# A change to a kernel

A Trainium2 kernel in Tile for eight cores. Each change is traced through the code before it is run; then its result is given, and at the end why.

## The inputs

From the reference program:

~~~python
kernel_name = 'mk_seq_postln_d1_jaxref_r8_7fd003'
~~~

The reference program's inputs, by name, type and shape, before any split over the cores:

~~~text
L0_attn_x: bfloat16 [8, 256, 128]
L0_ffn_wqkv: bfloat16 [2, 128, 1536]
L0_ffn_q_scale: bfloat16 [2, 64]
L0_ffn_k_scale: bfloat16 [2, 64]
L0_ffn_wo: bfloat16 [2, 512, 128]
L0_ffn_ln_g: bfloat16 [2, 128]
L0_ffn_ln_b: bfloat16 [2, 128]
L0_ffn_w1: bfloat16 [2, 128, 682]
L0_ffn_b1: bfloat16 [2, 682]
L0_ffn_w2: bfloat16 [2, 341, 128]
L0_ffn_b2: bfloat16 [2, 128]
~~~

## The kernel

This version passes the check below.

~~~python
import math
from contextlib import ExitStack
import ml_dtypes
import numpy as np
import concourse.bass as bass
from concourse import mybir
F32 = mybir.dt.float32
BF = mybir.dt.bfloat16
ALU = mybir.AluOpType
ACT = mybir.ActivationFunctionType
AX = mybir.AxisListType
NEG = -1.0e30
LN_EPS = 1e-5
SS_SCALE = float(2.0**20)
R_BACK = float(2.0**10)
R_CLIP = 1e12 / R_BACK
LN_EXP_SET = "natural_log_exp_and_others"
GELU_SET = "gelu_and_others"
CT1 = 136
def input_shard_spec():
    return {"L0_attn_x": (("core_a", "core_b", "hbm"), None, None)}
def _consts():
    p = np.arange(128)
    ident = np.eye(128, dtype=np.float32)
    m0 = np.where((p[None, :] <= p[:, None]) & (p[:, None] - p[None, :] <= 64), 0.0, NEG)
    m1 = np.full((128, 128), NEG)
    for q in range(64):
        for c in range(64):
            if c <= q:
                m1[q, c] = 0.0
                m1[64 + q, 64 + c] = 0.0
            if c >= q:
                m1[q, 64 + c] = 0.0
                m1[64 + q, c] = 0.0
    cen = ident - 1.0 / 128.0
    ones_mean = np.full((128, 128), 1.0 / 128.0)
    mask4 = np.zeros((128, 4))
    mask4[p, (p // 8) % 4] = 1.0
    ind = np.zeros((128, 2))
    ind[:64, 0] = 1.0
    ind[64:, 1] = 1.0
    one = np.ones((128, 2))
    pack = [ident, mask4, ind, one, m0, m0.T, m1, m1.T, cen, ones_mean, 2 * ident]
    names = ["ident", "mask4", "ind", "one", "m0", "mt0", "m1", "mt1", "cen", "mean", "two"]
    offs, o = {}, 0
    for n, a in zip(names, pack):
        offs[n] = (o, a.shape[1])
        o += a.shape[1]
    arr = np.concatenate(pack, axis=1).astype(ml_dtypes.bfloat16)
    n = 256
    dh = 64
    half = np.arange(0, dh, 2, dtype=np.float64)
    inv = 1.0 / 10000.0 ** (half / dh)
    t = np.arange(n, dtype=np.float64)
    fr = t[:, None] * inv[None, :]
    base = (half + 0.4 * dh) / (1.4 * dh)
    sc = base[None, :] ** ((t - n // 2) / 32.0)[:, None]
    cos, sin = np.cos(fr), np.sin(fr)
    tab = np.zeros((2, 128, 2, 2, 64))
    for s, f in ((0, sc * 8.0), (1, 1.0 / sc)):
        f = f * R_BACK
        c2 = np.concatenate([cos * f, cos * f], axis=1)
        s2 = np.concatenate([sin * f, -sin * f], axis=1)
        tab[:, :, 0, s, :] = c2.reshape(2, 128, 64)
        tab[:, :, 1, s, :] = s2.reshape(2, 128, 64)
    tab = tab.transpose(1, 0, 2, 3, 4).reshape(128, 512).astype(np.float32)
    return arr, offs, tab
def kernel(tc, ins, outs):
    nc = tc.nc
    E = mybir.EngineType
    with ExitStack() as st:
        sb = st.enter_context(tc.tile_pool(name="sb", bufs=1))
        wk = st.enter_context(tc.tile_pool(name="wk", bufs=2))
        ps = st.enter_context(tc.tile_pool(name="ps", bufs=8, space=bass.MemoryType.PSUM))
        st.enter_context(tc.manual_schedule(engines={E.PE, E.Activation, E.DVE, E.Pool, E.SP}))
        _body(tc, nc, sb, wk, ps, ins, outs)
def _body(tc, nc, sb, wk, ps, ins, outs):
    x_in = ins["L0_attn_x"]
    wqkv_in, wo_in = ins["L0_ffn_wqkv"], ins["L0_ffn_wo"]
    w1_in, w2_in = ins["L0_ffn_w1"], ins["L0_ffn_w2"]
    carr, offs, tabarr = _consts()
    cdram = nc.inline_tensor(carr, name="consts_bf")
    tdram = nc.inline_tensor(tabarr, name="rope_tab")
    def bank(shape, dt=F32):
        return ps.tile(shape, dt, name="bank")
    V, S, G, T = nc.vector, nc.scalar, nc.gpsimd, nc.tensor
    mm = T.matmul
    acc = dict(start=False, stop=True, skip_group_check=True)
    ct1 = sb.tile([128, CT1], BF, name="ct1")
    ct2 = sb.tile([128, carr.shape[1] - CT1], BF, name="ct2")
    xt = sb.tile([128, 2, 128], BF, name="xt")
    nc.scalar.dma_start(out=ct1[:], in_=cdram[:, 0:CT1])
    nc.sync.dma_start(out=xt[:], in_=x_in[0].rearrange("(p two) d -> p two d", two=2))
    S.preload_act_table_set(LN_EXP_SET)
    def C(n):
        o, w = offs[n]
        return ct1[:, o : o + w] if o < CT1 else ct2[:, o - CT1 : o - CT1 + w]
    ident = C("ident")
    W, WO, W1, W2 = [], [], [], []
    for l in range(2):
        W.append(sb.tile([128, 3, 8, 64], BF, name=f"wqkv{l}"))
        WO.append(sb.tile([128, 4, 128], BF, name=f"wo{l}"))
        W1.append(sb.tile([128, 2, 384], BF, name=f"w1_{l}"))
        W2.append(sb.tile([128, 3, 128], BF, name=f"w2_{l}"))
    tabf = sb.tile([128, 512], F32, name="tabf")
    qsk = sb.tile([128, 2, 2, 64], BF, name="qsk")
    lnr = sb.tile([4, 128], BF, name="lnr")
    b1r = sb.tile([1, 2, 2, 384], BF, name="b1r")
    b2r = sb.tile([1, 2, 128], BF, name="b2r")
    onesz = sb.tile([1, 257], BF, name="onesz")
    xv = sb.tile([128, 16, 9], BF, name="xv")
    H = [sb.tile([128, 257], BF, name=f"h{l}") for l in range(2)]
    OT = [sb.tile([128, 4, 257], BF, name=f"ot{l}") for l in range(2)]
    U = [sb.tile([128, 3, 257], BF, name=f"u{l}") for l in range(2)]
    epst = sb.tile([128, 1], F32, name="epst")
    V.memset(epst[:], LN_EPS)
    mhalf = sb.tile([128, 1], F32, name="mhalf")
    V.memset(mhalf[:], -0.5)
    G.memset(xv[:], 1.0)
    G.memset(onesz[:], 1.0)
    G.memset(onesz[:, 0:1], 0.0)
    G.memset(H[0][:, 0:1], 0.0)
    G.memset(b1r[:, :, :, 341:384], 0.0)
    for l in range(2):
        G.memset(W1[l][:, :, 341:384], 0.0)
        G.memset(W2[l][:, 2, :], 0.0)
        G.memset(OT[l][:, :, 0:1], 0.0)
        G.memset(U[l][:, :, 0:1], 0.0)
    nc.sync.dma_start(out=tabf[:], in_=tdram[:, :])
    for s, nm in ((0, "L0_ffn_q_scale"), (1, "L0_ffn_k_scale")):
        nc.sync.dma_start(out=qsk[:, :, s, :], in_=ins[nm][:, :].unsqueeze(0).to_broadcast([128, 2, 64]))
    nc.sync.dma_start(out=W[0][:].rearrange("p s h d -> p (s h d)"), in_=wqkv_in[0])
    nc.sync.dma_start(out=ct2[:], in_=cdram[:, CT1:])
    for l in range(2):
        if l:
            nc.sync.dma_start(out=W[l][:].rearrange("p s h d -> p (s h d)"), in_=wqkv_in[l])
        for g in range(2):
            nc.sync.dma_start(
                out=WO[l][64 * g : 64 * g + 64, :, :],
                in_=wo_in[l, 256 * g : 256 * g + 256, :].rearrange("(i d) m -> d i m", d=64),
            )
        nc.sync.dma_start(out=W1[l][:, :, 0:341], in_=w1_in[l].rearrange("p (s c) -> p s c", s=2))
        if not l:
            nc.sync.dma_start(out=lnr[0:2, :], in_=ins["L0_ffn_ln_g"][:, :])
            nc.sync.dma_start(out=lnr[2:4, :], in_=ins["L0_ffn_ln_b"][:, :])
            nc.sync.dma_start(
                out=b1r[:, :, :, 0:341], in_=ins["L0_ffn_b1"][:, :].rearrange("l (s c) -> l s c", s=2).unsqueeze(0)
            )
            nc.sync.dma_start(out=b2r[:], in_=ins["L0_ffn_b2"][:, :].unsqueeze(0))
        nc.sync.dma_start(out=W2[l][:, 0:2, :], in_=w2_in[l, 0:256, :].rearrange("(c p) m -> p c m", p=128))
        nc.sync.dma_start(out=W2[l][0:85, 2, :], in_=w2_in[l, 256:341, :])
    def ln_tok(src_ap, out_ap, tag):
        stt = wk.tile([128, 6], F32, name="bst_" + tag)
        V.bn_stats(stt[:], src_ap)
        mv = wk.tile([128, 2], F32, name="bmv_" + tag)
        V.bn_aggr(mv[:], stt[:])
        r = wk.tile([128, 1], F32, name="rs_" + tag)
        if tag == "z":
            ve = wk.tile([128, 1], F32, name="ve_" + tag)
            G.tensor_tensor(ve[:], mv[:, 1:2], epst[:], op=ALU.add)
            G.tensor_tensor(r[:], ve[:], mhalf[:], op=ALU.pow)
        else:
            lv = wk.tile([128, 1], F32, name="lv_" + tag)
            S.activation(lv[:], mv[:, 1:2], ACT.Ln, bias=epst[:])
            S.activation(r[:], lv[:], ACT.Exp, scale=-0.5)
        V.tensor_scalar(out_ap, src_ap, mv[:, 0:1], r[:], op0=ALU.subtract, op1=ALU.mult)
    x0 = sb.tile([128, 2, 128], BF, name="x0")
    xTs = sb.tile([128, 128], BF, name="xTs")
    xm4 = sb.tile([128, 4, 128], BF, name="xm4")
    pxT = [bank([128, 128]), bank([128, 128])]
    for b in pxT:
        mm(b[:], xt[:, 0, :], ident, start=True, stop=True)
    S.activation(xTs[:], pxT[0][:], ACT.Copy)
    V.tensor_tensor(
        xm4[:],
        pxT[1][:].unsqueeze(1).to_broadcast([128, 4, 128]),
        C("mask4").unsqueeze(2).to_broadcast([128, 4, 128]),
        op=ALU.mult,
    )
    S.activation(xv[:, :, 0:8], xt[:, 0, :].rearrange("p (h e) -> p h e", h=16), ACT.Copy)
    sc0 = 1.0 / math.sqrt(8.0)
    negm0 = sb.tile([128, 16], BF, name="negm0")
    P0 = sb.tile([128, 16, 64], BF, name="P0")
    sbk = []
    for rg in range(4):
        b = bank([128, 4, 64])
        sbk.append(b)
        r = slice(32 * rg, 32 * rg + 32)
        for sg in range(2):
            c = slice(64 * sg, 64 * sg + 64)
            mm(b[c, :, :], xTs[r, c], xm4[r, :, c], start=True, stop=True, tile_position=(32 * rg, 64 * sg))
    po = bank([128, 16, 9])
    for rg in range(4):
        V.tensor_reduce(negm0[:, 4 * rg : 4 * rg + 4], sbk[rg][:], axis=AX.X, op=ALU.max, negate=True)
    ln_tok(xt[:, 1, :], x0[:, 1, :], "a")
    def s0_max(rg):
        for sg in range(2):
            c = slice(64 * sg, 64 * sg + 64)
            for j in range(4):
                k = 4 * rg + j
                mm(sbk[rg][c, j, :], negm0[c, k : k + 1].to_broadcast([64, 64]), ident[c, c], **acc)
        S.activation(P0[:, 4 * rg : 4 * rg + 4, :], sbk[rg][:], ACT.Exp, scale=sc0)
    def s0_pv(rg):
        for h in range(4 * rg, 4 * rg + 4):
            for sg in range(2):
                c = slice(64 * sg, 64 * sg + 64)
                mm(po[c, h, :], P0[c, h, :], xv[c, h, :], start=True, stop=True)
    s0_max(0)
    s0_max(1)
    for rg in range(4):
        if rg + 2 < 4:
            s0_max(rg + 2)
        s0_pv(rg)
    rd0 = sb.tile([128, 16], F32, name="rd0")
    V.reciprocal(rd0[:], po[:, :, 8])
    a0 = sb.tile([128, 16, 8], F32, name="a0")
    V.tensor_tensor(a0[:], po[:, :, 0:8], rd0[:].unsqueeze(2).to_broadcast([128, 16, 8]), op=ALU.mult)
    r0 = sb.tile([128, 128], F32, name="r0")
    V.tensor_tensor(r0[:], a0[:].rearrange("p h e -> p (h e)"), xt[:, 0, :], op=ALU.add)
    ln_tok(r0[:], x0[:, 0, :], "b")
    X0T = sb.tile([128, 256], BF, name="X0T")
    pT0 = [bank([128, 2, 128]), bank([128, 2, 128])]
    for b in pT0:
        for par in (1, 0):
            mm(b[:, par, :], x0[:, par, :], ident, start=True, stop=True)
    pv = [b[:].rearrange("p r i -> p i r") for b in pT0]
    S.activation(H[0][0:64, 0:256].rearrange("p (i r) -> p i r", r=2), pv[0][0:64], ACT.Copy)
    V.tensor_copy(H[0][64:128, 1:257].rearrange("p (i r) -> p i r", r=2), pv[1][64:128])
    S.activation(X0T[:].rearrange("p (i r) -> p i r", r=2), pv[0], ACT.Copy)
    lnc = sb.tile([128, 4], F32, name="lnc")
    lbc = sb.tile([128, 2], BF, name="lbc")
    tab, WOC = [None] * 2, [None] * 2
    def prep_tab(l):
        tb = sb.tile([128, 2, 2, 8, 64], BF, name=f"tab{l}")
        tab[l] = tb
        for t in range(2):
            for ab in range(2):
                o = 128 * (2 * t + ab)
                G.tensor_tensor(
                    tb[:, t, ab].rearrange("p (i s) d -> p i (s d)", s=2),
                    tabf[:, o : o + 128].unsqueeze(1).to_broadcast([128, 4, 128]),
                    qsk[:, l, :, :].rearrange("p s d -> p (s d)").unsqueeze(1).to_broadcast([128, 4, 128]),
                    op=ALU.mult,
                )
    def prep_ln():
        plc = bank([128, 4])
        mm(plc[:], lnr[:], ident[0:4, 0:4], start=True, stop=True)
        V.tensor_copy(lnc[:], plc[:])
        V.tensor_copy(lbc[:], plc[:, 2:4])
    def prep_wo(l):
        rs = sb.tile([128, 8], F32, name=f"wors{l}")
        V.tensor_reduce(rs[:], WO[l][:].rearrange("p i (f m) -> p (i f) m", f=2), axis=AX.X, op=ALU.add)
        V.tensor_scalar(rs[:], rs[:], -1.0 / 128.0, None, op0=ALU.mult)
        woc = sb.tile([128, 4, 2, 128], BF, name=f"woc{l}")
        rsv = rs[:].rearrange("p (i f) -> p i f", f=2)
        for f in range(2):
            same = slice(64 * f, 64 * f + 64)
            other = slice(64 - 64 * f, 128 - 64 * f)
            sbc = rsv[:, :, f : f + 1].to_broadcast([128, 4, 64])
            G.tensor_tensor(woc[:, :, f, same], WO[l][:, :, same], sbc, op=ALU.add)
            G.tensor_copy(woc[:, :, f, other], sbc)
        WOC[l] = woc
    QK, VT = {}, {}
    def attention(l, t):
        Hl, Wl, tb = H[l], W[l], tab[l]
        c0 = 128 * t
        hT = Hl[:, c0 : c0 + 128]
        AB = wk.tile([128, 2, 4, 2, 2, 64], BF, name="AB")
        sqs, pqks = [], []
        for g in range(2):
            pqT = bank([128, 4, 128])
            for c in range(4):
                s, h = c % 2, 4 * g + 2 * (c // 2)
                mm(pqT[:, c, :], Wl[:, s, h : h + 2, :].rearrange("p h d -> p (h d)"), hT, start=True, stop=True)
            sq = wk.tile([128, 4, 128], BF, name=f"sq{g}")
            S.activation(sq[:], pqT[:], ACT.Square)
            sqs.append(sq)
        yield
        pss = bank([128, 16])
        for g in range(2):
            pqk = bank([128, 8, 64])
            mm(
                pqk[:].rearrange("p (h s) d -> p h s d", s=2),
                hT,
                Wl[:, 0:2, 4 * g : 4 * g + 4, :].rearrange("p s h d -> p h s d"),
                start=True,
                stop=True,
            )
            for c in range(4):
                k = 8 * g + 4 * (c // 2) + c % 2
                mm(pss[:, k : k + 3 : 2], sqs[g][:, c, :], C("ind"), start=True, stop=True)
            lns = wk.tile([128, 8], F32, name="lns")
            S.activation(lns[:], pss[:, 8 * g : 8 * g + 8], ACT.Ln, scale=SS_SCALE)
            rr = wk.tile([128, 8], F32, name="rr")
            S.activation(rr[:], lns[:], ACT.Exp, scale=-0.5)
            qn = wk.tile([128, 8, 64], BF, name="qn")
            V.scalar_tensor_tensor(
                qn[:], rr[:].unsqueeze(2).to_broadcast([128, 8, 64]), R_CLIP, pqk[:], op0=ALU.min, op1=ALU.mult
            )
            A = AB[:, 0, :, :, g, :].rearrange("p i s d -> p (i s) d")
            B = AB[:, 1, :, :, g, :].rearrange("p i s (f e) -> p (i s) f e", f=2)
            V.tensor_tensor(A, qn[:], tb[:, t, 0], op=ALU.mult)
            for f in range(2):
                es, eo = slice(32 * f, 32 * f + 32), 1 - f
                V.tensor_tensor(B[:, :, eo, :], qn[:, :, es], tb[:, t, 1, :, es], op=ALU.mult)
            yield
        pvv = bank([128, 512])
        mm(pvv[:], hT, Wl[:, 2, :, :], start=True, stop=True)
        v = wk.tile([128, 8, 64], BF, name=f"v{t}")
        S.activation(v[:].rearrange("p h d -> p (h d)"), pvv[:], ACT.Copy)
        VT[t] = v
        if t == 1:
            pvm = bank([128, 512])
            mm(pvm[0:64, :], Hl[:, 128:192], Wl[:, 2, :, :], start=True, stop=True)
            mm(pvm[64:128, :], Hl[:, 64:128], Wl[:, 2, :, :], start=True, stop=True)
            vm = wk.tile([128, 8, 64], BF, name="vmix")
            S.activation(vm[:].rearrange("p h d -> p (h d)"), pvm[:], ACT.Copy)
        yield
        qk = wk.tile([128, 4, 2, 128], BF, name=f"qk{t}")
        QK[t] = qk
        for hf in range(2):
            pr = bank([128, 2, 2, 128])
            for ii in range(2):
                i = 2 * hf + ii
                for s in range(2):
                    mm(pr[:, ii, s, :], AB[:, 0, i, s].rearrange("p g d -> p (g d)"), ident, start=True, stop=False)
                    mm(pr[:, ii, s, :], AB[:, 1, i, s].rearrange("p g d -> p (g d)"), ident, start=False, stop=True)
            S.activation(qk[:, 2 * hf : 2 * hf + 2, :, :], pr[:], ACT.Copy)
        yield
        k0 = QK[0]
        mS, mT = (C("m0"), C("mt0")) if t == 0 else (C("m1"), C("mt1"))
        negm = wk.tile([128, 8], BF, name="negm")
        pSs = []
        for g in range(2):
            pS = bank([128, 4, 128])
            mm(pS[:], ident, mS.unsqueeze(1).to_broadcast([128, 4, 128]), start=True, stop=True)
            pSs.append(pS)
        for g in range(2):
            gr = slice(64 * g, 64 * g + 64)
            pS = pSs[g]
            for i in range(4):
                if t == 0:
                    mm(pS[:, i, :], qk[gr, i, 0, :], qk[gr, i, 1, :], **acc)
                else:
                    mm(pS[:, i, 0:64], qk[gr, i, 0, :], qk[gr, i, 1, 0:64], **acc)
                    mm(pS[0:64, i, 64:128], qk[gr, i, 0, 0:64], k0[gr, i, 1, 64:128], **acc)
                    mm(pS[64:128, i, 64:128], qk[gr, i, 0, 64:128], qk[gr, i, 1, 64:128], **acc)
            V.tensor_reduce(negm[:, 4 * g : 4 * g + 4], pS[:], axis=AX.X, op=ALU.max, negate=True)
        pSTs = []
        for g in range(2):
            pST = bank([128, 4, 128])
            mm(pST[:], ident, mT.unsqueeze(1).to_broadcast([128, 4, 128]), start=True, stop=True)
            pSTs.append(pST)
        for g in range(2):
            gr = slice(64 * g, 64 * g + 64)
            pST = pSTs[g]
            for i in range(4):
                if t == 0:
                    mm(pST[:, i, :], qk[gr, i, 1, :], qk[gr, i, 0, :], **acc)
                else:
                    mm(pST[0:64, i, :], qk[gr, i, 1, 0:64], qk[gr, i, 0, :], **acc)
                    mm(pST[64:128, i, 0:64], k0[gr, i, 1, 64:128], qk[gr, i, 0, 0:64], **acc)
                    mm(pST[64:128, i, 64:128], qk[gr, i, 1, 64:128], qk[gr, i, 0, 64:128], **acc)
        yield
        PT = []
        for g in range(2):
            for i in range(4):
                k = 4 * g + i
                mm(pSTs[g][:, i, :], negm[:, k : k + 1].to_broadcast([128, 128]), ident, **acc)
            pt = wk.tile([128, 4, 128], BF, name=f"pt{g}")
            S.activation(pt[:], pSTs[g][:], ACT.Exp)
            PT.append(pt)
        yield
        pd = bank([128, 8])
        pn = bank([128, 4, 128])
        for g in range(2):
            gr = slice(64 * g, 64 * g + 64)
            for i in range(4):
                mm(pd[:, 4 * g + i : 4 * g + i + 1], PT[g][:, i, :], C("one")[:, 0:1], start=True, stop=True)
            for i in range(4):
                h = 4 * g + i
                if t == 0:
                    mm(pn[gr, i, :], v[:, h, :], PT[g][:, i, :], start=True, stop=True)
                else:
                    mm(pn[gr, i, 0:64], vm[:, h, :], PT[g][:, i, 0:64], start=True, stop=True)
                    mm(pn[gr, i, 64:128], v[:, h, :], PT[g][:, i, 64:128], start=True, stop=True)
        rd = wk.tile([128, 8], BF, name="rd")
        with nc.allow_low_precision(reason="softmax denominators multiply bf16 values"):
            V.reciprocal(rd[:], pd[:])
        nsb = wk.tile([128, 4, 128], BF, name="nsb")
        S.activation(nsb[:], pn[:], ACT.Copy)
        pR = bank([128, 4, 128])
        for g in range(2):
            for i in range(4):
                k = 4 * g + i
                mm(pR[64 * g : 64 * g + 64, i, :], rd[:, k : k + 1].to_broadcast([128, 64]), ident, start=True, stop=True)
        V.tensor_tensor(OT[l][:, :, 1 + c0 : 129 + c0], nsb[:], pR[:], op=ALU.mult)
        yield
    PGA = {}
    def ffn_bias(l, t):
        pg = bank([128, 3, 128])
        pa = bank([128, 3, 128])
        for pp, s in ((pg, 1), (pa, 0)):
            for c in range(3):
                cs = slice(128 * c, 128 * c + 128)
                mm(pp[:, c, :], b1r[0:1, l, s, cs], onesz[0:1, 1:129], start=(c == 0), stop=True, skip_group_check=True)
                mm(pp[:, c, :], W1[l][:, s, cs], lbc[:, l : l + 1].to_broadcast([128, 128]), **acc)
        PGA[t] = pg, pa
    def ffn_a(l, t):
        c0 = 128 * t
        ph = bank([128, 128])
        mm(ph[:], C("cen"), H[l][:, c0 : c0 + 128], start=True, stop=False)
        for f in range(2):
            o = c0 + 1 - f
            for i in range(4):
                mm(ph[:], WOC[l][:, i, f, :], OT[l][:, i, o : o + 128], start=False, stop=(f == 1 and i == 3))
        sq = wk.tile([128, 128], BF, name="hsq")
        S.activation(sq[:], ph[:], ACT.Square)
        pvr = bank([128, 128])
        mm(pvr[:], C("mean"), sq[:], start=True, stop=True)
        lv = wk.tile([128, 128], F32, name="hlv")
        S.activation(lv[:], pvr[:], ACT.Ln, bias=epst[:])
        r = wk.tile([128, 128], F32, name="hrs")
        S.activation(r[:], lv[:], ACT.Exp, scale=-0.5)
        hn = wk.tile([128, 128], BF, name="hn")
        V.scalar_tensor_tensor(hn[:], ph[:], lnc[:, l : l + 1], r[:], op0=ALU.mult, op1=ALU.mult)
        yield
        pg, pa = PGA[t]
        for pp, s in ((pg, 1), (pa, 0)):
            for c in range(3):
                mm(pp[:, c, :], W1[l][:, s, 128 * c : 128 * c + 128], hn[:], **acc)
    def ffn_b(l, t):
        pg, pa = PGA[t]
        c0 = 128 * t
        gl = wk.tile([128, 3, 128], BF, name="gl")
        S.activation(gl[:], pg[:], ACT.Gelu)
        V.tensor_tensor(U[l][:, :, 1 + c0 : 129 + c0], pa[:], gl[:], op=ALU.mult)
    def next_h(l, t):
        c0 = 128 * t
        ph = bank([128, 128])
        mm(ph[:], ident, H[l][:, c0 : c0 + 128], start=True, stop=True)
        for f in range(2):
            rows = slice(64 * f, 64 * f + 64)
            o = c0 + 1 - f
            mm(ph[rows, :], b2r[0:1, l, rows], onesz[0:1, o : o + 128], **acc)
            for i in range(4):
                mm(ph[rows, :], WO[l][:, i, rows], OT[l][:, i, o : o + 128], **acc)
            for c in range(3):
                mm(ph[rows, :], W2[l][:, c, rows], U[l][:, c, o : o + 128], **acc)
        V.tensor_copy(H[l + 1][:, c0 : c0 + 128], ph[:])
    mine = sb.tile([128, 2, 128], BF, name="mine")
    def final_a(t):
        c = slice(1 + 128 * t, 129 + 128 * t)
        pz = bank([128, 128])
        mm(pz[:], X0T[:, 128 * t : 128 * t + 128], C("two"), start=True, stop=False)
        for l in range(2):
            mm(pz[:], onesz[0:1, 1:129], b2r[0:1, l, :], start=False, stop=False)
            for i in range(4):
                mm(pz[:], OT[l][:, i, c], WO[l][:, i, :], start=False, stop=False)
        for k in range(3):
            mm(pz[:], U[0][:, k, c], W2[0][:, k, :], start=False, stop=False)
        return pz
    def final_b(t, pz):
        c = slice(1 + 128 * t, 129 + 128 * t)
        for k in range(3):
            mm(pz[:], U[1][:, k, c], W2[1][:, k, :], start=False, stop=(k == 2))
        ln_tok(pz[:], mine[:, t, :], "z")
    def interleave(a, b, skew):
        ga, gb = [a, b]
        n = 0
        da = db = False
        while not (da and db):
            if not da:
                da = next(ga, "end") == "end"
            if n >= skew and not db:
                db = next(gb, "end") == "end"
            n += 1
    prep_tab(0)
    prep_wo(0)
    prep_tab(1)
    prep_wo(1)
    prep_ln()
    for l in range(2):
        interleave(attention(l, 0), attention(l, 1), 2)
        fa = [ffn_a(l, t) for t in range(2)]
        for t in range(2):
            ffn_bias(l, t)
            next(fa[t])
        S.preload_act_table_set(GELU_SET)
        for t in range(2):
            next(fa[t], None)
            ffn_b(l, t)
        if l == 0:
            S.preload_act_table_set(LN_EXP_SET)
            for t in range(2):
                next_h(l, t)
        else:
            pz = [final_a(t) for t in range(2)]
            for t in range(2):
                final_b(t, pz[t])
    every = sb.tile([128, 8, 2, 128], BF, name="every")
    with tc.collective(replica_groups=[list(range(8))], shared_outs=[every[:]], sems=1) as cc:
        (recv,) = cc.sems
        cc.remote_dma_broadcast_einops(
            every[:].rearrange("p r t d -> p r (t d)"),
            mine[:].rearrange("p t d -> p (t d)"),
            remote_sem=recv,
            repeat="R p f -> S p R f",
        )
        cc.wait_inc(recv, 16, acquire=[every[:]])
    o = outs[0]
    for t in range(2):
        eng = nc.sync if t == 0 else nc.scalar
        eng.dma_start(
            out=o[:, 128 * t : 128 * t + 128, :].rearrange("r p d -> p r d"),
            in_=every[:, :, t, :],
        )
~~~

## The check

Each version is built for the chip and then run in the instruction-level simulator with its race detector on. The run must end, and the outputs must be finite and agree with the reference within bounds. A version can fail by a data race, a semaphore race, a deadlock, NaN or inf, wrong values, a read of memory that it has not written, or a refusal by the build. The simulator fills memory that was never written with NaN and refuses most reads of bytes that still belong to an earlier tile. Tile gives a tile its slot at its first write; tiles of one tag take their slots in the order in which the code first writes them, while other ready work may be reordered; a deadlock over slots is found when the kernel is built.

## Change 1, to the kernel above

~~~diff
--- before.py
+++ after.py
@@ -40,8 +40,8 @@
     ind[:64, 0] = 1.0
     ind[64:, 1] = 1.0
     one = np.ones((128, 2))
-    pack = [ident, mask4, ind, one, m0, m0.T, m1, m1.T, cen, ones_mean, 2 * ident]
-    names = ["ident", "mask4", "ind", "one", "m0", "mt0", "m1", "mt1", "cen", "mean", "two"]
+    pack = [ident, mask4, ind, one, m0, m0.T, m1, m1.T, cen, ones_mean]
+    names = ["ident", "mask4", "ind", "one", "m0", "mt0", "m1", "mt1", "cen", "mean"]
     offs, o = {}, 0
     for n, a in zip(names, pack):
         offs[n] = (o, a.shape[1])
@@ -106,8 +106,9 @@
     qsk = sb.tile([128, 2, 2, 64], BF, name="qsk")
     lnr = sb.tile([4, 128], BF, name="lnr")
     b1r = sb.tile([1, 2, 2, 384], BF, name="b1r")
-    b2r = sb.tile([1, 2, 128], BF, name="b2r")
-    onesz = sb.tile([1, 257], BF, name="onesz")
+    b2r = sb.tile([2, 2, 128], BF, name="b2r")
+    b2f = sb.tile([1, 128], BF, name="b2f")
+    onesz = sb.tile([2, 257], BF, name="onesz")
     xv = sb.tile([128, 16, 9], BF, name="xv")
     H = [sb.tile([128, 257], BF, name=f"h{l}") for l in range(2)]
     OT = [sb.tile([128, 4, 257], BF, name=f"ot{l}") for l in range(2)]
@@ -119,7 +120,10 @@
     G.memset(xv[:], 1.0)
     G.memset(onesz[:], 1.0)
     G.memset(onesz[:, 0:1], 0.0)
+    G.memset(onesz[0:1, 0:1], 1.0)
+    G.memset(b2r[:], 0.0)
     G.memset(H[0][:, 0:1], 0.0)
+    G.memset(H[0][0:64, 256:257], 0.0)
     G.memset(b1r[:, :, :, 341:384], 0.0)
     for l in range(2):
         G.memset(W1[l][:, :, 341:384], 0.0)
@@ -146,7 +150,10 @@
             nc.sync.dma_start(
                 out=b1r[:, :, :, 0:341], in_=ins["L0_ffn_b1"][:, :].rearrange("l (s c) -> l s c", s=2).unsqueeze(0)
             )
-            nc.sync.dma_start(out=b2r[:], in_=ins["L0_ffn_b2"][:, :].unsqueeze(0))
+            for f in range(2):
+                fs = slice(64 * f, 64 * f + 64)
+                nc.sync.dma_start(out=b2r[f : f + 1, :, fs], in_=ins["L0_ffn_b2"][:, fs].unsqueeze(0))
+            nc.sync.dma_start(out=b2f[:], in_=ins["L0_ffn_b2"][1:2, :])
         nc.sync.dma_start(out=W2[l][:, 0:2, :], in_=w2_in[l, 0:256, :].rearrange("(c p) m -> p c m", p=128))
         nc.sync.dma_start(out=W2[l][0:85, 2, :], in_=w2_in[l, 256:341, :])
     def ln_tok(src_ap, out_ap, tag):
@@ -164,6 +171,12 @@
             S.activation(lv[:], mv[:, 1:2], ACT.Ln, bias=epst[:])
             S.activation(r[:], lv[:], ACT.Exp, scale=-0.5)
         V.tensor_scalar(out_ap, src_ap, mv[:, 0:1], r[:], op0=ALU.subtract, op1=ALU.mult)
+    RS = [None, None]
+    def prep_rs(l):
+        rs = sb.tile([128, 8], F32, name=f"wors{l}")
+        V.tensor_reduce(rs[:], WO[l][:].rearrange("p i (f m) -> p (i f) m", f=2), axis=AX.X, op=ALU.add)
+        V.tensor_scalar(rs[:], rs[:], -1.0 / 128.0, None, op0=ALU.mult)
+        RS[l] = rs
     x0 = sb.tile([128, 2, 128], BF, name="x0")
     xTs = sb.tile([128, 128], BF, name="xTs")
     xm4 = sb.tile([128, 4, 128], BF, name="xm4")
@@ -192,7 +205,6 @@
     po = bank([128, 16, 9])
     for rg in range(4):
         V.tensor_reduce(negm0[:, 4 * rg : 4 * rg + 4], sbk[rg][:], axis=AX.X, op=ALU.max, negate=True)
-    ln_tok(xt[:, 1, :], x0[:, 1, :], "a")
     def s0_max(rg):
         for sg in range(2):
             c = slice(64 * sg, 64 * sg + 64)
@@ -211,6 +223,8 @@
         if rg + 2 < 4:
             s0_max(rg + 2)
         s0_pv(rg)
+    ln_tok(xt[:, 1, :], x0[:, 1, :], "a")
+    prep_rs(0)
     rd0 = sb.tile([128, 16], F32, name="rd0")
     V.reciprocal(rd0[:], po[:, :, 8])
     a0 = sb.tile([128, 16, 8], F32, name="a0")
@@ -218,7 +232,6 @@
     r0 = sb.tile([128, 128], F32, name="r0")
     V.tensor_tensor(r0[:], a0[:].rearrange("p h e -> p (h e)"), xt[:, 0, :], op=ALU.add)
     ln_tok(r0[:], x0[:, 0, :], "b")
-    X0T = sb.tile([128, 256], BF, name="X0T")
     pT0 = [bank([128, 2, 128]), bank([128, 2, 128])]
     for b in pT0:
         for par in (1, 0):
@@ -226,10 +239,9 @@
     pv = [b[:].rearrange("p r i -> p i r") for b in pT0]
     S.activation(H[0][0:64, 0:256].rearrange("p (i r) -> p i r", r=2), pv[0][0:64], ACT.Copy)
     V.tensor_copy(H[0][64:128, 1:257].rearrange("p (i r) -> p i r", r=2), pv[1][64:128])
-    S.activation(X0T[:].rearrange("p (i r) -> p i r", r=2), pv[0], ACT.Copy)
     lnc = sb.tile([128, 4], F32, name="lnc")
     lbc = sb.tile([128, 2], BF, name="lbc")
-    tab, WOC = [None] * 2, [None] * 2
+    tab, WOC, B1C = [None] * 2, [None] * 2, [None] * 2
     def prep_tab(l):
         tb = sb.tile([128, 2, 2, 8, 64], BF, name=f"tab{l}")
         tab[l] = tb
@@ -248,11 +260,8 @@
         V.tensor_copy(lnc[:], plc[:])
         V.tensor_copy(lbc[:], plc[:, 2:4])
     def prep_wo(l):
-        rs = sb.tile([128, 8], F32, name=f"wors{l}")
-        V.tensor_reduce(rs[:], WO[l][:].rearrange("p i (f m) -> p (i f) m", f=2), axis=AX.X, op=ALU.add)
-        V.tensor_scalar(rs[:], rs[:], -1.0 / 128.0, None, op0=ALU.mult)
         woc = sb.tile([128, 4, 2, 128], BF, name=f"woc{l}")
-        rsv = rs[:].rearrange("p (i f) -> p i f", f=2)
+        rsv = RS[l][:].rearrange("p (i f) -> p i f", f=2)
         for f in range(2):
             same = slice(64 * f, 64 * f + 64)
             other = slice(64 - 64 * f, 128 - 64 * f)
@@ -260,6 +269,17 @@
             G.tensor_tensor(woc[:, :, f, same], WO[l][:, :, same], sbc, op=ALU.add)
             G.tensor_copy(woc[:, :, f, other], sbc)
         WOC[l] = woc
+    def prep_bias(l):
+        pb = bank([128, 6])
+        for s in range(2):
+            for c in range(3):
+                k = 3 * s + c
+                cs = slice(128 * c, 128 * c + 128)
+                mm(pb[:, k : k + 1], b1r[0:1, l, s, cs], onesz[0:1, 1:2], start=(k == 0), stop=True, skip_group_check=True)
+                mm(pb[:, k : k + 1], W1[l][:, s, cs], lbc[:, l : l + 1], **acc)
+        b1c = sb.tile([128, 6], BF, name=f"b1c{l}")
+        V.tensor_copy(b1c[:], pb[:])
+        B1C[l] = b1c
     QK, VT = {}, {}
     def attention(l, t):
         Hl, Wl, tb = H[l], W[l], tab[l]
@@ -335,32 +355,33 @@
             pS = bank([128, 4, 128])
             mm(pS[:], ident, mS.unsqueeze(1).to_broadcast([128, 4, 128]), start=True, stop=True)
             pSs.append(pS)
-        for g in range(2):
-            gr = slice(64 * g, 64 * g + 64)
+        grs = [slice(0, 64), slice(64, 128)]
+        for i in range(4):
+            for g, gr in enumerate(grs):
+                mm(pSs[g][:, i, 0:64], qk[gr, i, 0, :], qk[gr, i, 1, 0:64], **acc)
+            for g, gr in enumerate(grs):
+                if t == 1:
+                    mm(pSs[g][0:64, i, 64:128], qk[gr, i, 0, 0:64], k0[gr, i, 1, 64:128], **acc)
+                mm(pSs[g][64:128, i, 64:128], qk[gr, i, 0, 64:128], qk[gr, i, 1, 64:128], **acc)
+        for g in range(2):
             pS = pSs[g]
-            for i in range(4):
-                if t == 0:
-                    mm(pS[:, i, :], qk[gr, i, 0, :], qk[gr, i, 1, :], **acc)
-                else:
-                    mm(pS[:, i, 0:64], qk[gr, i, 0, :], qk[gr, i, 1, 0:64], **acc)
-                    mm(pS[0:64, i, 64:128], qk[gr, i, 0, 0:64], k0[gr, i, 1, 64:128], **acc)
-                    mm(pS[64:128, i, 64:128], qk[gr, i, 0, 64:128], qk[gr, i, 1, 64:128], **acc)
             V.tensor_reduce(negm[:, 4 * g : 4 * g + 4], pS[:], axis=AX.X, op=ALU.max, negate=True)
         pSTs = []
         for g in range(2):
             pST = bank([128, 4, 128])
             mm(pST[:], ident, mT.unsqueeze(1).to_broadcast([128, 4, 128]), start=True, stop=True)
             pSTs.append(pST)
-        for g in range(2):
-            gr = slice(64 * g, 64 * g + 64)
-            pST = pSTs[g]
-            for i in range(4):
-                if t == 0:
-                    mm(pST[:, i, :], qk[gr, i, 1, :], qk[gr, i, 0, :], **acc)
-                else:
-                    mm(pST[0:64, i, :], qk[gr, i, 1, 0:64], qk[gr, i, 0, :], **acc)
-                    mm(pST[64:128, i, 0:64], k0[gr, i, 1, 64:128], qk[gr, i, 0, 0:64], **acc)
-                    mm(pST[64:128, i, 64:128], qk[gr, i, 1, 64:128], qk[gr, i, 0, 64:128], **acc)
+        for i in range(4):
+            if t == 0:
+                for g, gr in enumerate(grs):
+                    mm(pSTs[g][0:64, i, :], qk[gr, i, 1, 0:64], qk[gr, i, 0, :], **acc)
+                    mm(pSTs[g][64:128, i, 64:128], qk[gr, i, 1, 64:128], qk[gr, i, 0, 64:128], **acc)
+            else:
+                for g, gr in enumerate(grs):
+                    mm(pSTs[g][0:64, i, :], qk[gr, i, 1, 0:64], qk[gr, i, 0, :], **acc)
+                    mm(pSTs[g][64:128, i, 0:64], k0[gr, i, 1, 64:128], qk[gr, i, 0, 0:64], **acc)
+                for g, gr in enumerate(grs):
+                    mm(pSTs[g][64:128, i, 64:128], qk[gr, i, 1, 64:128], qk[gr, i, 0, 64:128], **acc)
         yield
         PT = []
         for g in range(2):
@@ -374,15 +395,18 @@
         pd = bank([128, 8])
         pn = bank([128, 4, 128])
         for g in range(2):
-            gr = slice(64 * g, 64 * g + 64)
             for i in range(4):
                 mm(pd[:, 4 * g + i : 4 * g + i + 1], PT[g][:, i, :], C("one")[:, 0:1], start=True, stop=True)
-            for i in range(4):
+        for i in range(4):
+            for g, gr in enumerate(grs):
                 h = 4 * g + i
                 if t == 0:
                     mm(pn[gr, i, :], v[:, h, :], PT[g][:, i, :], start=True, stop=True)
                 else:
                     mm(pn[gr, i, 0:64], vm[:, h, :], PT[g][:, i, 0:64], start=True, stop=True)
+            if t == 1:
+                for g, gr in enumerate(grs):
+                    h = 4 * g + i
                     mm(pn[gr, i, 64:128], v[:, h, :], PT[g][:, i, 64:128], start=True, stop=True)
         rd = wk.tile([128, 8], BF, name="rd")
         with nc.allow_low_precision(reason="softmax denominators multiply bf16 values"):
@@ -390,22 +414,13 @@
         nsb = wk.tile([128, 4, 128], BF, name="nsb")
         S.activation(nsb[:], pn[:], ACT.Copy)
         pR = bank([128, 4, 128])
-        for g in range(2):
-            for i in range(4):
+        for i in range(4):
+            for g in range(2):
                 k = 4 * g + i
                 mm(pR[64 * g : 64 * g + 64, i, :], rd[:, k : k + 1].to_broadcast([128, 64]), ident, start=True, stop=True)
         V.tensor_tensor(OT[l][:, :, 1 + c0 : 129 + c0], nsb[:], pR[:], op=ALU.mult)
         yield
     PGA = {}
-    def ffn_bias(l, t):
-        pg = bank([128, 3, 128])
-        pa = bank([128, 3, 128])
-        for pp, s in ((pg, 1), (pa, 0)):
-            for c in range(3):
-                cs = slice(128 * c, 128 * c + 128)
-                mm(pp[:, c, :], b1r[0:1, l, s, cs], onesz[0:1, 1:129], start=(c == 0), stop=True, skip_group_check=True)
-                mm(pp[:, c, :], W1[l][:, s, cs], lbc[:, l : l + 1].to_broadcast([128, 128]), **acc)
-        PGA[t] = pg, pa
     def ffn_a(l, t):
         c0 = 128 * t
         ph = bank([128, 128])
@@ -418,6 +433,11 @@
         S.activation(sq[:], ph[:], ACT.Square)
         pvr = bank([128, 128])
         mm(pvr[:], C("mean"), sq[:], start=True, stop=True)
+        pg = bank([128, 3, 128])
+        pa = bank([128, 3, 128])
+        for pp, s in ((pg, 1), (pa, 0)):
+            mm(pp[:], ident, B1C[l][:, 3 * s : 3 * s + 3].unsqueeze(2).to_broadcast([128, 3, 128]), start=True, stop=True)
+        PGA[t] = pg, pa
         lv = wk.tile([128, 128], F32, name="hlv")
         S.activation(lv[:], pvr[:], ACT.Ln, bias=epst[:])
         r = wk.tile([128, 128], F32, name="hrs")
@@ -425,79 +445,82 @@
         hn = wk.tile([128, 128], BF, name="hn")
         V.scalar_tensor_tensor(hn[:], ph[:], lnc[:, l : l + 1], r[:], op0=ALU.mult, op1=ALU.mult)
         yield
-        pg, pa = PGA[t]
         for pp, s in ((pg, 1), (pa, 0)):
             for c in range(3):
                 mm(pp[:, c, :], W1[l][:, s, 128 * c : 128 * c + 128], hn[:], **acc)
-    def ffn_b(l, t):
-        pg, pa = PGA[t]
-        c0 = 128 * t
         gl = wk.tile([128, 3, 128], BF, name="gl")
         S.activation(gl[:], pg[:], ACT.Gelu)
         V.tensor_tensor(U[l][:, :, 1 + c0 : 129 + c0], pa[:], gl[:], op=ALU.mult)
-    def next_h(l, t):
+    def next_a(l, t):
         c0 = 128 * t
-        ph = bank([128, 128])
-        mm(ph[:], ident, H[l][:, c0 : c0 + 128], start=True, stop=True)
-        for f in range(2):
-            rows = slice(64 * f, 64 * f + 64)
-            o = c0 + 1 - f
-            mm(ph[rows, :], b2r[0:1, l, rows], onesz[0:1, o : o + 128], **acc)
-            for i in range(4):
-                mm(ph[rows, :], WO[l][:, i, rows], OT[l][:, i, o : o + 128], **acc)
-            for c in range(3):
-                mm(ph[rows, :], W2[l][:, c, rows], U[l][:, c, o : o + 128], **acc)
-        V.tensor_copy(H[l + 1][:, c0 : c0 + 128], ph[:])
+        n = 128 + t
+        ph = bank([128, 129])
+        mm(ph[:, 0:n], ident, H[l][:, c0 : c0 + n], start=True, stop=True)
+        mm(ph[:, 0:n], b2r[:, l, :], onesz[:, c0 : c0 + n], **acc)
+        for i in range(4):
+            for f in range(2):
+                rows = slice(64 * f, 64 * f + 64)
+                o = c0 + 1 - f
+                m = 128 + t * f
+                mm(ph[rows, 0:m], WO[l][:, i, rows], OT[l][:, i, o : o + m], **acc)
+        return ph
+    def next_b(l, t, ph):
+        c0 = 128 * t
+        n = 128 + t
+        for c in range(3):
+            for f in range(2):
+                rows = slice(64 * f, 64 * f + 64)
+                o = c0 + 1 - f
+                m = 128 + t * f
+                mm(ph[rows, 0:m], W2[l][:, c, rows], U[l][:, c, o : o + m], **acc)
+        V.tensor_copy(H[l + 1][:, c0 : c0 + n], ph[:, 0:n])
     mine = sb.tile([128, 2, 128], BF, name="mine")
     def final_a(t):
         c = slice(1 + 128 * t, 129 + 128 * t)
         pz = bank([128, 128])
-        mm(pz[:], X0T[:, 128 * t : 128 * t + 128], C("two"), start=True, stop=False)
-        for l in range(2):
-            mm(pz[:], onesz[0:1, 1:129], b2r[0:1, l, :], start=False, stop=False)
-            for i in range(4):
-                mm(pz[:], OT[l][:, i, c], WO[l][:, i, :], start=False, stop=False)
-        for k in range(3):
-            mm(pz[:], U[0][:, k, c], W2[0][:, k, :], start=False, stop=False)
+        mm(pz[:], onesz[0:1, 1:129], b2f[:], start=True, stop=True)
+        for hh in H:
+            mm(pz[:], hh[0:64, 128 * t : 128 * t + 128], ident[0:64, :], **acc)
+        for hh in H:
+            mm(pz[:], hh[64:128, c], ident[64:128, :], **acc)
+        for i in range(4):
+            mm(pz[:], OT[1][:, i, c], WO[1][:, i, :], **acc)
         return pz
     def final_b(t, pz):
         c = slice(1 + 128 * t, 129 + 128 * t)
         for k in range(3):
-            mm(pz[:], U[1][:, k, c], W2[1][:, k, :], start=False, stop=(k == 2))
+            mm(pz[:], U[1][:, k, c], W2[1][:, k, :], **acc)
         ln_tok(pz[:], mine[:, t, :], "z")
-    def interleave(a, b, skew):
-        ga, gb = [a, b]
-        n = 0
-        da = db = False
-        while not (da and db):
-            if not da:
-                da = next(ga, "end") == "end"
-            if n >= skew and not db:
-                db = next(gb, "end") == "end"
-            n += 1
     prep_tab(0)
+    prep_ln()
     prep_wo(0)
-    prep_tab(1)
-    prep_wo(1)
-    prep_ln()
     for l in range(2):
-        interleave(attention(l, 0), attention(l, 1), 2)
-        fa = [ffn_a(l, t) for t in range(2)]
-        for t in range(2):
-            ffn_bias(l, t)
-            next(fa[t])
+        ga = [attention(l, 0), attention(l, 1)]
+        fa = [ffn_a(l, 0), ffn_a(l, 1)]
+        for t in (0, 0, 0, 1, 0, 1, 0, 1, 0, 1, 0, 1):
+            next(ga[t])
+        if l == 0:
+            prep_rs(1)
+            prep_bias(0)
+            prep_tab(1)
+            prep_wo(1)
+        for t in (0, 1, 1):
+            next(ga[t])
+        next(fa[0])
+        next(ga[1])
+        next(fa[1])
         S.preload_act_table_set(GELU_SET)
+        nx = [next_a(l, t) if l == 0 else final_a(t) for t in range(2)]
         for t in range(2):
             next(fa[t], None)
-            ffn_b(l, t)
         if l == 0:
             S.preload_act_table_set(LN_EXP_SET)
             for t in range(2):
-                next_h(l, t)
+                next_b(l, t, nx[t])
+            prep_bias(1)
         else:
-            pz = [final_a(t) for t in range(2)]
             for t in range(2):
-                final_b(t, pz[t])
+                final_b(t, nx[t])
     every = sb.tile([128, 8, 2, 128], BF, name="every")
     with tc.collective(replica_groups=[list(range(8))], shared_outs=[every[:]], sems=1) as cc:
         (recv,) = cc.sems
~~~

### Trace

1. Hunks in order.
 - Constants: "two" is dropped, so `carr` and `ct2` narrow by 128 columns.
 - `b2r` becomes [2,2,128], `b2f` [1,128] is new, `onesz` becomes [2,257].
 - Memsets are added on `onesz[0:1, 0:1]`, `b2r` and `H[0][0:64, 256:257]`.
 - The `b2` load becomes three DMAs.
 - `prep_rs` is split out of `prep_wo`; `ln_tok(..., "a")` moves after the s0 loop.
 - `X0T` goes; `prep_bias` with `B1C` is added.
 - The score, value and `pR` matmuls are reordered; at t=0 one score block is omitted.
 - `ffn_bias` goes; `pg`/`pa` are seeded in `ffn_a`; `ffn_b` is merged into it.
 - `next_h` becomes `next_a`/`next_b` with 129 columns at t=1.
 - `final_a` sums `H[0]` and `H[1]` by 64-row halves.
 - The driver gets a fixed generator order.

2. Constants. The first four entries are 128+4+2+2 = 136 columns, which is still `CT1`. `C("two")` had one reader, in the old `final_a`, and that line is gone. The offsets of the rest do not move.

3. Bias rows. Does `onesz` hold the right shift? Row 0 is one everywhere after `G.memset(onesz[0:1, 0:1], 1.0)`; row 1 has zero at column 0. `b2r` row f is filled only on `fs`, the rest from `G.memset(b2r[:], 0.0)`. The product of `b2r[:, l, :]` with `onesz[:, c0 : c0 + n]` gives b2 on rows 0–63 at every column, and on rows 64–127 everywhere but column 0. The old loop gave the same with o = c0+1 and o = c0. Both operands span partitions 0–1, so K=2 matches. Memset and DMA overlap in `b2r`, but these are tile accesses that Tile orders.

4. `prep_rs`. `RS[0]` is set before `prep_wo(0)`, and `prep_rs(1)` comes before `prep_wo(1)`. `WO[l]` is read whole, and its two DMA halves cover 128 partitions. This closes.

5. `prep_bias`. One bank, six columns. Only k=0 has `start=True`, so the Trainium skill's PSUM page gives clear bits on the other five columns: the `b1r` product overwrites and the `W1` product adds. `lbc` comes from `prep_ln()`, called earlier. `b1c` column 3s+c holds the bias for output partition p. In `ffn_a`, `ident` times the broadcast `B1C[l][:, 3 * s : 3 * s + 3]` puts that value on [p, c, :], as the removed pair did. For l=1 it runs at the end of the l=0 trip, before any use.

6. Attention at t=0. Is the missing block needed? Queries 0–63 against keys 64–127 have c > q, where `m0` is -1e30. The mask matmul writes that alone, and the exponential is 0 as before. The transposed form omits keys 64–127 for queries 0–63, the same block. At t=1 all blocks remain: for `pSs` the `k0` block lies at [0:64, 64:128], for `pSTs` at [64:128, 0:64].

7. Row tiles in attention. The loops now alternate g=0 (rows 0–63) and g=1 (rows 64–127). g=0 always writes `pSs[0]` or `pSTs[0]` and g=1 the other bank, so different row tiles never share a bank here. `pn` and `pR` share a bank between g=0 and g=1, but these have K=128 and separate output partitions, that is column tiles. This closes.

8. Generators. `attention` has eight yields: one after `pqT`, two in the g loop, then v, qk, scores, PT, end. The first tuple advances t=0 seven times and t=1 five. Then (0,1,1) makes 8 and 7, and the lone `next(ga[1])` makes 8. No unguarded `next` meets the end. `next(fa[0])` reads `OT` columns 0–128, written by t=0's eighth stage and the memset of column 0. `next(fa[1])` follows t=1's eighth stage.

9. Banks. Can eight run out? After `next(fa[0])`, `pg0` and `pa0` stay live. t=1's last stage adds `pd`, `pn`, `pR`, giving 5. `ffn_a(1)` adds `ph`, `pvr`, `pg1`, `pa1`, for 9 if none had ended, but `pd`, `pn` and `pR` are read before `OT` is complete, which `ffn_a(1)` needs to finish `ph`. The last readers of those three depend on nothing later. `nx` then makes 4+2 = 6 live. Slots come from a free pool, so no tile has to wait for `pg0` itself. At t=1 stage 6 the four score banks stand beside `pd`, `pn`, `pR` of t=0, giving 7. No cycle follows from the printed lines.

10. `next_a`/`next_b`. For t=1, n=129 and `H[l][:, 128:257]` is read. Column 256 has rows 64–127 from `V.tensor_copy(H[0][64:128, 1:257]...)` and rows 0–63 from the new memset. With f=1, o=128 and m=129, `OT` and `U` end at 257; with f=0, o=129 and m=128, also 257. The output columns are written 0–127 and 128–256, so all of `H[1]` exists. Upper column 0 stays 0.

11. `final_a`, values. H0+H1 is 2·x0 + b2[0] + OT0·WO0 + U0·W2[0]; `b2f` adds b2[1], then layer 1's terms follow. The lower half is read at 128t and the upper at 128t+1, which undoes the shift. The sum equals the old one up to bf16 rounding of `H`.

12. `final_a`, array tiles. `mm(pz[:], hh[0:64, 128 * t : 128 * t + 128], ident[0:64, :], **acc)` runs for both H, then `mm(pz[:], hh[64:128, c], ident[64:128, :], **acc)` for both. Operands at rows 0–63 use row tile 0, those at 64–127 row tile 64. All four write the same 128 partitions × 128 columns of the one bank `pz`. May the second and third overlap? The Trainium skill's TensorE page says that tiles in different row groups run concurrently, starting about 4 ns apart. Its PSUM page says that different row tiles cannot access one bank at the same time, that software must synchronise them, and that two writes from different row tiles of one tiling mode into one bank × quadrant raise a collision at four or more columns. Here there are 128 columns.

13. Is there a wait between them? Both are PE instructions, and H[0] and H[1] are both complete before the third starts, so nothing from another engine separates them. Tile gives two TensorE writes to one bank queue order only, which does not cover different row tiles. Column tiles do not separate them either, since M=128 covers all four quadrants in both. The earlier split cases differ: `s0_max` and `s0_pv` pair rows 0–63 with output partitions 0–63 and rows 64–127 with 64–127, so their quadrants are disjoint, and the first `sbk` writes give each `rg` its own bank. The suspicion stays open and becomes the finding.

14. Weighing. Indices, shapes, masks, first writes and generator counts close. The fault left is the `pz` bank written from row tiles 0 and 64 back to back, at l=1, for t=0 and t=1. It sits in issue order on every schedule; the doubt is whether the check follows row tiles. A slot deadlock is a weaker second. The forecast is a PSUM bank conflict in `final_a`.

Verdict before the run: it fails with a data race (chance of passing: 36 in 100).

### Result

The version failed with a data race.

~~~text
concourse.bass_interp.WorkerRaceCondition: Worker process crashed during simulation: 1 (exit code 1), 2 (exit code 1), 3 (exit code 1), 4 (exit code 1), 5 (exit code 1), 6 (exit code 1), 7 (exit code 1), 8 (exit code 1)
Worker 1 raised bass_rust.PsumBankConflict: PSUM bank conflict (core 0): PE WRITE(bank_1210) and the earlier PE WRITE(bank_1210) both use PSUM bank 4, partitions 0-31, and nothing orders them: the earlier instruction is PE instruction #1324 and engine PE is only synchronized with PE instructions through #1312. PSUM collision: two Tensor Engine matmuls from different row tiles (stationary operands at SBUF partitions 0 and 64, tiling mode 64x128) write the same PSUM bank quadrant (partitions 0-127 and 0-127) without ordering. The PE array runs different row tiles of one tiling mode concurrently; [cut]
Prior Instruction I-1213 :  PE Matmult out=[dt.float32@bank_1210_set:[[128, 128], [1, 128]]] in=[dt.bfloat16@ct1_105_set:[[136, 64], [1, 128]], dt.bfloat16@h1_128_set:[[257, 64], [1, 128]]] start_tensor_calc=False stop_tensor_calc=True tile_size=(64, 128) tile_position=(0, 0) ldweights=False  layer=timed_kernel
Current Instruction I-1214 :  PE Matmult out=[dt.float32@bank_1210_set:[[128, 128], [1, 128]]] in=[dt.bfloat16@ct1_105_set+8704:[[136, 64], [1, 128]], dt.bfloat16@h0_127_set+16449:[[257, 64], [1, 128]]] start_tensor_calc=False stop_tensor_calc=True tile_size=(64, 128) tile_position=(64, 0) ldweights=False  layer=timed_kernel
Prior Instruction Traceback:
File "kernel.py", line 76, in kernel
_body(tc, nc, sb, wk, ps, ins, outs)
File "kernel.py", line 513, in _body
nx = [next_a(l, t) if l == 0 else final_a(t) for t in range(2)]
File "kernel.py", line 483, in final_a
mm(pz[:], hh[0:64, 128 * t : 128 * t + 128], ident[0:64, :], **acc)
~~~

## Trying a fix

Steps 12 and 13 found it: I-1213 is the `h1` read at rows 0-63, I-1214 the `h0` read at rows 64-127, mode 64x128. Both write all 128 partitions of `bank_1210`, which is `pz` in `final_a`, in PSUM bank 4, with no wait between them.

~~~diff
--- before.py
+++ after.py
@@ -481,7 +481,7 @@
         mm(pz[:], onesz[0:1, 1:129], b2f[:], start=True, stop=True)
         for hh in H:
-            mm(pz[:], hh[0:64, 128 * t : 128 * t + 128], ident[0:64, :], **acc)
+            mm(pz[:, 0:64], hh[:, 128 * t : 128 * t + 128], ident[:, 0:64], **acc)
         for hh in H:
-            mm(pz[:], hh[64:128, c], ident[64:128, :], **acc)
+            mm(pz[:, 64:128], hh[:, c], ident[:, 64:128], **acc)
         for i in range(4):
             mm(pz[:], OT[1][:, i, c], WO[1][:, i, :], **acc)
~~~

With K=128 no pair of row tiles remains in `pz`. `ident[:, 0:64]` selects rows 0-63 and `ident[:, 64:128]` the rest, so both shifts stay. The zero rows now meet the other half of `hh`, where NaN would spread; columns 0 to 256 of `H[0]` and `H[1]` are all written. No bank is added. The code after `final_a`, not yet run, and the bf16 rounding of `H` remain small risks. Chance of passing: 91 in 100.

The patched version passed the check.

The pass confirms that the two half-width writes close the fault, and it lets the code after `final_a` run in the simulator; no chip ran it. The patch cures the fault: K=128 leaves one row tile, so the array cannot run the two halves side by side. That gives up the overlap of row tiles in these lines and nothing else of the change. The printed code shows no other place to mend.

## Why change 1 failed

The deciding rule stands in the message and in the Trainium skill's PSUM page: different row tiles of one tiling mode run concurrently and may not write one bank quadrant unless software orders them. Before the change `final_a` read `X0T` with `C("two")` over all 128 partitions, so `pz` had no second row tile. A chip would be harmed: the skill records error 1004 at four or more fp32 columns. This kernel on a chip: not run.

The trace in hindsight. Steps 12 and 13 decided it, naming the second and third of the four half-row matmuls of `final_a`. Step 13 also rightly sets the earlier split cases aside. Step 14's "the doubt is whether the check follows row tiles" is settled: it does. Step 14's "slot deadlock" is settled too: the kernel was built and simulated, and the patched version keeps that driver order and builds. Step 9 closed it on "No cycle follows from the printed lines", without a slot-by-slot order. Step 5's "as the removed pair did" passes over a rounding: `b1c` is bf16, where the removed pair summed in fp32 PSUM. The closures of steps 3, 6 and 10, and step 5's apart from that rounding, stand in code that the patched version keeps, and the sum of step 11 is the one it forms, now in two column halves of `pz`.

To carry over. When a change splits one accumulation into matmuls over different SBUF partition ranges, check whether matmuls from different row tiles of one tiling mode write the same PSUM bank and quadrant with nothing to order them; TensorE queue order alone does not.
